# A change to a kernel

A Trainium2 kernel in Tile for eight cores. Each change is traced through the code before it is run; then its result is given, and at the end why.

## The inputs

From the reference program:

~~~python
kernel_name = 'mk_cond_resid_d2_seqx_r8_57bb48'
~~~

The reference program's inputs, by name, type and shape, before any split over the cores:

~~~text
x: bfloat16 [128, 32, 128]
cond_8: bfloat16 [128, 8]
L0_cond_W_base: bfloat16 [128, 128]
L0_cond_b_base: bfloat16 [128]
L0_cond_As: bfloat16 [8, 16, 128]
L0_cond_Bs: bfloat16 [8, 128, 16]
L1_cond_skill_gate: bfloat16 [8, 128, 512]
L1_cond_skill_up: bfloat16 [8, 128, 512]
L1_cond_skill_down: bfloat16 [8, 512, 128]
L1_cond_shared_gate: bfloat16 [128, 512]
L1_cond_shared_up: bfloat16 [128, 512]
L1_cond_shared_down: bfloat16 [512, 128]
~~~

## The kernel

This version passes the check below.

~~~python
import ml_dtypes
import numpy as np
import concourse.bass as bass
import concourse.tile as tile
from concourse import mybir
from concourse.dve_ops import TENSOR_TENSOR_REDUCE
from concourse.masks import make_identity
BF = mybir.dt.bfloat16
F32 = mybir.dt.float32
I32 = mybir.dt.int32
U32 = mybir.dt.uint32
U16 = mybir.dt.uint16
ACT = mybir.ActivationFunctionType
ALU = mybir.AluOpType
AX = mybir.AxisListType
ET = mybir.EngineType
R8 = ("core_a", "core_b", "hbm")
NS = 129
def input_shard_spec():
    return {"x": (R8, None, None), "cond_8": (R8, None)}
def _table():
    t = np.zeros((16, 192), np.float32)
    for s in range(16):
        t[s, 0:128] = 8.0 * ((np.arange(128) % 16) == s)
        t[s, 128:144] = s < np.arange(16)
        t[s, 128 + s] = -100.0
        t[s, 144] = 2.0 * s
    t[:, 145:153] = np.arange(8)
    t[:, 153:161] = 16 * np.arange(8) + 100
    t[:, 161:177] = np.arange(16) - 100
    return t.astype(ml_dtypes.bfloat16)
def kernel(tc: tile.TileContext, ins: dict, outs: list) -> None:
    nc = tc.nc
    out = outs[0]
    x, cond = ins["x"], ins["cond_8"]
    table = nc.inline_tensor(_table(), name="route_table")
    with (
        tc.sbuf_pool(name="const", bufs=1) as cp,
        tc.sbuf_pool(name="wts", bufs=1) as wp,
        tc.sbuf_pool(name="act", bufs=1) as ap,
        tc.sbuf_pool(name="work", bufs=3) as kp,
        tc.psum_pool(name="pg", bufs=3) as pg,
        tc.psum_pool(name="pu", bufs=2) as pu,
        tc.psum_pool(name="py", bufs=1) as py,
        tc.manual_schedule(),
    ):
        xtok = ap.tile([128, 4, 128], BF, name="xtok")
        nc.sync.dma_start(out=xtok[:].rearrange("p j f -> p (j f)"),
                          in_=x[:, :, :].rearrange("s t f -> (s t f)").rearrange("(p f) -> p f", p=128))
        as_ = cp.tile([128, 128], BF, name="as_")
        nc.sync.dma_start(out=as_[:], in_=ins["L0_cond_As"][:, :, :].rearrange("e r c -> (e r) c"))
        cond16 = cp.tile([16, 8], BF, name="cond16")
        nc.scalar.dma_start(out=cond16[:], in_=cond[:, :])
        bs = cp.tile([128, 8, 16], BF, name="bs")
        nc.scalar.dma_start(out=bs[:], in_=ins["L0_cond_Bs"][:, :, :].rearrange("e o r -> o e r"))
        nc.scalar.preload_act_table(ACT.Gelu_apprx_tanh)
        ct = cp.tile([16, 192], BF, name="ct")
        nc.gpsimd.dma_start(out=ct[:], in_=table[:, :])
        ident = cp.tile([128, 128], BF, name="ident")
        make_identity(nc, ident[:])
        wb = cp.tile([128, 128], BF, name="wb")
        nc.gpsimd.dma_start(out=wb[:], in_=ins["L0_cond_W_base"][:, :])
        bb = cp.tile([128, 1], BF, name="bb")
        nc.gpsimd.dma_start(out=bb[:], in_=ins["L0_cond_b_base"][:].rearrange("(p o) -> p o", o=1))
        sg = wp.tile([128, 512], BF, name="sg")
        su = wp.tile([128, 512], BF, name="su")
        sd = wp.tile([128, 4, 128], BF, name="sd")
        WG = [wp.tile([128, 2, 512], BF, name=f"wg{j}") for j in range(4)]
        WU = [wp.tile([128, 2, 512], BF, name=f"wu{j}") for j in range(4)]
        WD = [wp.tile([128, 2, 4, 128], BF, name=f"wd{j}") for j in range(4)]
        def ldg(t, n, j):
            nc.sync.dma_start(out=t[j][:], in_=ins[n][2 * j:2 * j + 2].rearrange("e h i -> h e i"))
        def ldd(j):
            nc.sync.dma_start(out=WD[j][:].rearrange("p e c h -> p e (c h)"),
                              in_=ins["L1_cond_skill_down"][2 * j:2 * j + 2].rearrange("e (p c) h -> p e (c h)", c=4))
        nc.sync.dma_start(out=sg[:], in_=ins["L1_cond_shared_gate"][:, :])
        ldg(WG, "L1_cond_skill_gate", 0)
        nc.sync.dma_start(out=su[:], in_=ins["L1_cond_shared_up"][:, :])
        ldg(WU, "L1_cond_skill_up", 0)
        nc.sync.dma_start(out=sd[:], in_=ins["L1_cond_shared_down"][:, :].rearrange("(p c) h -> p c h", c=4))
        ldd(0)
        for j in range(1, 4):
            ldg(WG, "L1_cond_skill_gate", j)
            ldg(WU, "L1_cond_skill_up", j)
            ldd(j)
        zz = cp.tile([128, 512], BF, name="zz")
        nc.vector.memset(zz[:], 0.0)
        ones = cp.tile([16, 128], F32, name="ones")
        nc.vector.memset(ones[:], 1.0)
        oneb = cp.tile([16, 128], BF, name="oneb")
        nc.vector.memset(oneb[:], 1.0)
        xbuf = ap.tile([128, 3, 512], BF, name="xbuf")
        nc.gpsimd.memset(xbuf[:, 0, :].bitcast(F32), 0.0)
        nc.gpsimd.memset(xbuf[:, 2, :].bitcast(F32), 0.0)
        x1T = xbuf[:, 1, :]
        YP, YR, YE = 776 * 2, NS * 16, 520 * 2
        yall = ap.tile([128, YP + 2 * YR + YE], BF, name="yall")
        nc.vector.memset(yall[:, 0:YP].bitcast(F32), 0.0)
        nc.vector.memset(yall[:, YP + 2 * YR:].bitcast(F32), 0.0)
        nc.gpsimd.memset(yall[:, YP:YP + 2 * YR].bitcast(F32), 0.0)
        ybuf = [yall[:, YP + YR * h:YP + YR * h + YR] for h in range(2)]
        regs = {}
        for en, vs in ((nc.tensor, (1, 2, 4, 8, 32)), (nc.scalar, (1, 2, 4, 256)), (nc.vector, (1, 4, 16, 256))):
            regs[en.engine] = {v: en.to_reg(v) for v in vs}
        wm = pu.tile([128, 1024], F32, name="wm", tag="u")
        def warm(n, w=512):
            for i in range(n):
                nc.tensor.matmul(wm[:, 0:w], lhsT=zz[:, 0:128], rhs=zz[:, 0:w], start=True, stop=True)
        warm(4)
        cf = cp.tile([16, 8], F32, name="cf")
        nc.vector.tensor_copy(cf[:], cond16[:])
        crep = cp.tile([16, 8, 16], BF, name="crep")
        nc.vector.tensor_copy(crep[:], cond16[:].unsqueeze(2).to_broadcast([16, 8, 16]))
        m8 = cp.tile([16, 8], F32, name="m8")
        nc.vector.max(out=m8[:], in_=cf[:])
        ix = cp.tile([16, 8], U32, name="ix")
        nc.vector.max_index(out=ix[:], in_max=m8[:], in_values=cf[:])
        dd = cp.tile([16, 2], F32, name="dd")
        nc.vector.tensor_sub(dd[:, 0:1], m8[:, 0:1], m8[:, 1:2])
        nc.vector.tensor_sub(dd[:, 1:2], m8[:, 1:2], m8[:, 0:1])
        ixf = cp.tile([16, 2], F32, name="ixf")
        nc.vector.tensor_copy(ixf[:], ix[:, 0:2])
        tp = pg.tile([128, 4, 128], BF, name="tp", tag="g")
        for j in range(4):
            nc.tensor.transpose(tp[:, j, :], xtok[:, j, :], ident[:])
        pr = pg.tile([128, 512], F32, name="pr", tag="g")
        nc.tensor.matmul(pr[:, 16:32], lhsT=crep[:].rearrange("s e r -> s (e r)"), rhs=ident[0:16, 0:16], start=True, stop=True)
        tq = pg.tile([128, 3, 128], BF, name="tq", tag="g")
        l0w = cp.tile([128, 3, 128], BF, name="l0w")
        nc.tensor.transpose(tq[:, 0, :], as_[:], ident[:])
        nc.scalar.copy(l0w[:, 0, :], tq[:, 0, :])
        xT = ap.tile([128, 128, 4], BF, name="xT")
        nc.vector.tensor_copy(xT[:, 0:64, :].rearrange("p t j -> p j t"), tp[:, :, 0:64])
        nc.scalar.copy(xT[:, 64:128, :].rearrange("p t j -> p j t"), tp[:, :, 64:128])
        xTh = [xT[:, 64 * i:64 * i + 64, :].rearrange("p t j -> p (t j)") for i in range(2)]
        w2 = cp.tile([128, 16], F32, name="w2")
        nc.vector.tensor_scalar_mul(w2[:], pr[:, 16:32], 2.0)
        ph = pu.tile([128, 2, 512], F32, name="ph", tag="u")
        warm(1, 256)
        for i in range(2):
            nc.tensor.matmul(ph[:, 0, 256 * i:256 * i + 256], lhsT=l0w[:, 0, :], rhs=xTh[i], start=True, stop=True)
        nc.tensor.transpose(tq[:, 2, :], wb[:], ident[:])
        nc.tensor.transpose(tq[:, 1, :], bs[:].rearrange("o e r -> o (e r)"), ident[:])
        nc.scalar.copy(l0w[:, 1:3, :], tq[:, 1:3, :])
        mk = cp.tile([16, 2, 8], BF, name="mk")
        nc.vector.tensor_tensor(out=mk[:], in0=ct[:, 145:153].unsqueeze(1).to_broadcast([16, 2, 8]),
                                in1=ixf[:].unsqueeze(2).to_broadcast([16, 2, 8]), op=ALU.is_equal)
        mm = cp.tile([16, 8], BF, name="mm")
        nc.vector.tensor_add(mm[:], mk[:, 0, :], mk[:, 1, :])
        nc.tensor.matmul(pr[0:16, 0:8], lhsT=ct[:, 128:144], rhs=mm[:], start=True, stop=True)
        nc.tensor.matmul(pr[:, 8:16], lhsT=oneb[:], rhs=mm[:], start=True, stop=True)
        hts = ap.tile([128, 16, 32], BF, name="hts")
        for i in range(2):
            nc.vector.tensor_tensor(out=hts[:, 8 * i:8 * i + 8, :], in0=ph[:, 0, 256 * i:256 * i + 256].rearrange("p (s t) -> p s t", t=32),
                                    in1=w2[:, 8 * i:8 * i + 8].unsqueeze(2).to_broadcast([128, 8, 32]), op=ALU.mult)
        bbf = cp.tile([128, 1], F32, name="bbf")
        nc.scalar.copy(bbf[:], bb[:])
        oo = cp.tile([16, 8, 16], BF, name="oo")
        nc.vector.tensor_tensor(out=oo[:], in0=pr[0:16, 0:8].unsqueeze(2).to_broadcast([16, 8, 16]),
                                in1=ct[:, 161:177].unsqueeze(1).to_broadcast([16, 8, 16]), op=ALU.is_equal)
        cnt = cp.tile([1, 24], I32, name="cnt")
        nc.vector.tensor_scalar(out=cnt[:, 0:8], in0=pr[0:1, 8:16], scalar1=1.0, scalar2=None, op0=ALU.max)
        nc.vector.tensor_scalar(out=cnt[:, 8:16], in0=pr[0:1, 8:16], scalar1=1.0, scalar2=16.0, op0=ALU.max, op1=ALU.mult)
        nc.vector.tensor_scalar(out=cnt[:, 16:24], in0=pr[0:1, 8:16], scalar1=1.0, scalar2=64.0, op0=ALU.max, op1=ALU.mult)
        warm(2, 256)
        main0 = pg.tile([128, 256], F32, name="main0", tag="g")
        pi = py.tile([128, 512], F32, name="pi", tag="y")
        xl = cp.tile([16, 8], BF, name="xl")
        xi = cp.tile([128, 8], U16, name="xi")
        for i in range(2):
            o = main0[:] if i == 0 else ph[:, 1, 0:256]
            nc.tensor.matmul(o, lhsT=ident[:], rhs=xTh[i], start=True, stop=False)
            nc.tensor.matmul(o, lhsT=l0w[:, 2, :], rhs=xTh[i], start=False, stop=False)
            nc.tensor.matmul(o, lhsT=l0w[:, 1, :], rhs=hts[:, 8 * i:8 * i + 8, :].rearrange("p s t -> p (s t)"), start=False, stop=True)
            nc.scalar.activation(out=x1T[:, 256 * i:256 * i + 256], in_=o, func=ACT.Identity, bias=bbf[:], scale=1.0)
            if i == 0:
                for e in range(8):
                    nc.tensor.matmul(pi[0:16, 16 + e:17 + e], lhsT=oo[:, e, :], rhs=ct[:, 144:145], start=True, stop=True)
                nc.vector.tensor_copy(xl[:], pi[0:16, 16:24])
        nc.tensor.matmul(pi[:, 0:8], lhsT=ct[:, 0:128], rhs=xl[:], start=True, stop=True)
        nc.vector.tensor_copy(xi[:], pi[:, 0:8])
        th = cp.tile([16, 2], F32, name="th")
        nc.scalar.activation(out=th[:], in_=dd[:], func=ACT.Tanh, scale=0.5)
        xs = ap.tile([128, 8, 16, 32], BF, name="xs")
        for j in range(4):
            nc.gpsimd.indirect_copy(xs[:, 2 * j:2 * j + 2].rearrange("p e s t -> p (e s t)").bitcast(F32).rearrange("p (n t) -> p n t", t=16),
                                    x1T.bitcast(F32).rearrange("p (s t) -> p s t", t=16), xi[:, 2 * j:2 * j + 2], i_know_this_is_slow=True)
        def loads(eng_type, lo, hi):
            _, vals = nc.values_load_multi_w_load_instructions(
                cnt[0:1, lo:hi], engines=[eng_type], min_val=1, max_val=1024,
                skip_runtime_bounds_check_because="counts are clamped to 1..16 where they are computed")
            return vals
        pe_r, pe_o, ac_i, ac_o, dv_i, dv_o, dv_y, dv_w = [], [], [], [], [], [], [], []
        def pe_shapes():
            r = regs[ET.PE]
            pc = loads(ET.PE, 0, 16)
            for e in range(0, 8, 2):
                sr_ = [nc.tensor.shape_register(2 * e + i) for i in range(4)]
                one = (r[1], r[1])
                nc.tensor.move_shape(sr_, [sh for d in range(2) for sh in (
                    [(r[1], r[2]), (r[4], r[8]), (r[32], pc[e + d]), one], [(r[1], pc[8 + e + d]), one, one, one])])
                pe_r.extend([sr_[0], sr_[2]])
                pe_o.extend([sr_[1], sr_[3]])
        def act_shapes():
            r = regs[ET.Activation]
            acv = loads(ET.Activation, 8, 16)
            for e in range(0, 8, 2):
                sr_ = [nc.scalar.shape_register(2 * e + i) for i in range(4)]
                one = (r[1], r[1])
                nc.scalar.move_shape(sr_, [sh for d in range(2) for sh in (
                    [(r[1], acv[e + d]), (r[256], r[2]), one, one], [(r[4], acv[e + d]), (r[1], r[2]), one, one])])
                ac_i.extend([sr_[0], sr_[2]])
                ac_o.extend([sr_[1], sr_[3]])
        def dve_shapes():
            r = regs[ET.DVE]
            dvv = loads(ET.DVE, 0, 24)
            for e in range(8):
                rg = [nc.vector.shape_register(4 * e + i) for i in range(4)]
                one = (r[1], r[1])
                nc.vector.move_shape(rg, [[(r[256], r[4]), (r[1], dvv[8 + e]), one, one], [(r[1], dvv[16 + e]), one, one, one],
                                          [(r[1], dvv[8 + e]), one, one, one], [(0, r[16]), (r[1], dvv[e]), one, one]])
                dv_i.append(rg[0])
                dv_o.append(rg[1])
                dv_y.append(rg[2])
                dv_w.append(rg[3])
        hs = ap.tile([128, 4, 512], BF, name="hs")
        def shared_gu(cc):
            u = pu.tile([128, 2, 512], F32, name="u_s", tag="u")
            ge = kp.tile([128, 2, 512], BF, name="ge_s", tag="ge")
            for k in range(2):
                g = pg.tile([128, 512], F32, name="g_s", tag="g")
                nc.tensor.matmul(g[:], lhsT=sg[:, bass.ds(2 * cc + k, 128, step=4)], rhs=x1T, start=True, stop=True)
                nc.scalar.activation(out=ge[:, k, :], in_=g[:], func=ACT.Gelu_apprx_tanh)
            for k in range(2):
                nc.tensor.matmul(u[:, k, :], lhsT=su[:, bass.ds(2 * cc + k, 128, step=4)], rhs=x1T, start=True, stop=True)
            return u, ge
        def shared_mul(cc, u, ge):
            for k in range(2):
                nc.vector.tensor_tensor(out=hs[:, 2 * cc + k, :], in0=ge[:, k, :], in1=u[:, k, :], op=ALU.mult)
        us0, ge0 = shared_gu(0)
        wk = cp.tile([16, 2], F32, name="wk")
        nc.vector.tensor_scalar(out=wk[:], in0=th[:], scalar1=0.5, scalar2=0.5, op0=ALU.mult, op1=ALU.add)
        sr = cp.tile([16, 8], F32, name="sr")
        nc.vector.tensor_add(sr[:], pr[0:16, 0:8], ct[:, 153:161])
        pd = cp.tile([16, 2, 8], F32, name="pd")
        nc.vector.tensor_tensor(out=pd[:], in0=mk[:], in1=sr[:].unsqueeze(1).to_broadcast([16, 2, 8]), op=ALU.mult)
        sid = cp.tile([16, 2], F32, name="sid")
        nc.vector.reduce_sum(out=sid[:], in_=pd[:], axis=AX.X)
        sidb = cp.tile([16, 2], BF, name="sidb")
        nc.vector.tensor_copy(sidb[:], sid[:])
        pw = cp.tile([16, 2, 8], F32, name="pw")
        nc.vector.tensor_tensor(out=pw[:], in0=mk[:], in1=wk[:].unsqueeze(2).to_broadcast([16, 2, 8]), op=ALU.mult)
        we = cp.tile([16, 8], F32, name="we")
        nc.vector.tensor_add(we[:], pw[:, 0, :], pw[:, 1, :])
        wt = cp.tile([16, 8, 16], F32, name="wt")
        nc.vector.tensor_tensor(out=wt[:], in0=oo[:], in1=we[:].unsqueeze(2).to_broadcast([16, 8, 16]), op=ALU.mult)
        nc.tensor.matmul(pi[:, 8:10], lhsT=ct[:, 0:128], rhs=sidb[:], start=True, stop=True)
        nc.tensor.matmul(pi[:, 128:256], lhsT=ones[:], rhs=wt[:].rearrange("p a b -> p (a b)"), start=True, stop=True)
        ciA = cp.tile([128, 2], U16, name="ciA")
        nc.vector.tensor_scalar(out=ciA[:], in0=pi[:, 8:10], scalar1=768.0, scalar2=None, op0=ALU.min)
        ciB = cp.tile([128, 2], U16, name="ciB")
        nc.vector.tensor_scalar(out=ciB[:], in0=pi[:, 8:10], scalar1=-760.0, scalar2=0.0, op0=ALU.add, op1=ALU.max)
        ws = cp.tile([128, 128], F32, name="ws")
        nc.vector.tensor_copy(ws[:], pi[:, 128:256])
        shared_mul(0, us0, ge0)
        us1, ge1 = shared_gu(1)
        shared_mul(1, us1, ge1)
        pe_shapes()
        act_shapes()
        dve_shapes()
        x1v = x1T.rearrange("p (t h j) -> p h j t", h=2, j=2)
        hsv = hs[:].rearrange("p c (t h j) -> p c h j t", h=2, j=2)
        acc = py.tile([128, 2, 256], F32, name="acc", tag="y")
        base = ap.tile([128, 2, 256], F32, name="base")
        def base_mm():
            for h in range(2):
                for j in range(2):
                    nc.tensor.matmul(acc[:, h, 128 * j:128 * j + 128], lhsT=x1v[:, h, j], rhs=ident[:], start=(h == 0 and j == 0), stop=False, skip_group_check=True)
            for h in range(2):
                for j in range(2):
                    for c in range(4):
                        nc.tensor.matmul(acc[:, h, 128 * j:128 * j + 128], lhsT=hsv[:, c, h, j], rhs=sd[:, c, :], start=False, stop=(c == 3), skip_group_check=True)
            nc.scalar.copy(base[:], acc[:])
        units = [(e, h) for e in range(8) for h in range(2)]
        G, U, GE, HH, Y = {}, {}, {}, {}, {}
        def rhs(i):
            e, h = units[i]
            return xs[:, e].rearrange("p s (q h j) -> p h s q j", h=2, j=2)[:, h].shape_from_register(pe_r[e])
        def mm_g(i, cc):
            e, h = units[i]
            G[i, cc] = pg.tile([128, 2, 256], F32, name="g_e", tag="g")
            for k in range(2):
                nc.tensor.matmul(G[i, cc][:, k, :].shape_from_register(pe_o[e]), lhsT=WG[e // 2][:, e % 2, bass.ds(2 * cc + k, 128, step=4)],
                                 rhs=rhs(i), start=True, stop=True)
        def mm_u(i):
            e, h = units[i]
            U[i] = pu.tile([128, 4, 256], F32, name="u_e", tag="u")
            for c in range(4):
                nc.tensor.matmul(U[i][:, c, :].shape_from_register(pe_o[e]), lhsT=WU[e // 2][:, e % 2, bass.ds(c, 128, step=4)],
                                 rhs=rhs(i), start=True, stop=True)
        def gelu(i):
            e, h = units[i]
            GE[i] = kp.tile([128, 256, 4], BF, name="ge_e", tag="ge")
            for cc in range(2):
                nc.scalar.activation(out=GE[i][:, :, 2 * cc:2 * cc + 2].rearrange("p f k -> p k f").shape_from_register(ac_o[e]),
                                     in_=G[i, cc][:].shape_from_register(ac_i[e]), func=ACT.Gelu_apprx_tanh)
        def mul(i):
            e, h = units[i]
            HH[i] = kp.tile([128, 4, 256], BF, name="hh", tag="hh")
            nc.vector.custom_op(TENSOR_TENSOR_REDUCE, out=HH[i][:].rearrange("p c f -> p f c").shape_from_register(dv_i[e]),
                                in0=U[i][:].rearrange("p c f -> p f c").shape_from_register(dv_i[e]),
                                in1=GE[i][:].rearrange("p f c -> p (f c)").shape_from_register(dv_o[e]), s0=0.0, s1=1.0)
        def mm_d(i):
            e, h = units[i]
            for c in range(4):
                nc.tensor.matmul(yps[:, h, :].shape_from_register(pe_o[e]), lhsT=WD[e // 2][:, e % 2, c, :],
                                 rhs=HH[i][:, c, :].shape_from_register(pe_o[e]), start=(c == 0), stop=(c == 3))
        def yev(i):
            e, h = units[i]
            o = 16 * (16 * e + (1 if e >= 6 else 0))
            nc.vector.custom_op(TENSOR_TENSOR_REDUCE, out=ybuf[h][:, o:o + 256].shape_from_register(dv_y[e]),
                                in0=ws[:, 16 * e:16 * e + 16].unsqueeze(2).to_broadcast([128, 16, 16]).shape_from_register(dv_w[e]),
                                in1=yps[:, h, :].shape_from_register(dv_y[e]), s0=0.0, s1=1.0)
        yg = [ap.tile([128, 2, 32, 16], BF, name=f"yg{h}") for h in range(2)]
        def ygather(h, b):
            sl = ybuf[h][:, 1536 * b:1552 + 512 * b]
            nc.gpsimd.indirect_copy(yg[h][:, b].rearrange("p n t -> p (n t)").bitcast(F32).rearrange("p (n t) -> p n t", t=8),
                                    sl.bitcast(F32).rearrange("p (s t) -> p s t", t=8), (ciB if b else ciA)[:], i_know_this_is_slow=True)
        def combine(fin, h, b):
            v = yg[h][:, b].rearrange("p (k s) (q j) -> p k j (s q)", k=2, j=2)
            for j in range(2):
                for k in range(2):
                    nc.tensor.matmul(fin[:, 128 * j:128 * j + 128], lhsT=v[:, k, j], rhs=ident[:], start=(b == 0 and j == 0 and k == 0),
                                     stop=(b == 1 and k == 1), skip_group_check=True)
        n = len(units)
        mm_g(0, 0)
        mm_g(0, 1)
        base_mm()
        yps = py.tile([128, 2, 256], F32, name="yps", tag="y")
        mm_u(0)
        fin = {}
        for i in range(n):
            gelu(i)
            mul(i)
            if i > 0:
                yev(i - 1)
            if i + 1 < n:
                mm_g(i + 1, 0)
                mm_u(i + 1)
                mm_g(i + 1, 1)
            mm_d(i)
            if 12 <= i < 14:
                ygather(i - 12, 0)
        yev(n - 1)
        osb = ap.tile([128, 2, 256], BF, name="osb")
        every = [ap.tile([128, 8, 256], BF, name=f"every{h}") for h in range(2)]
        fin = [pg.tile([128, 512], F32, name=f"fin{h}", tag="g") for h in range(2)]
        for h in range(2):
            combine(fin[h], h, 0)
        for h in range(2):
            ygather(h, 1)
            combine(fin[h], h, 1)
            nc.vector.tensor_tensor(out=osb[:, h, :], in0=fin[h][:, 0:256], in1=base[:, h, :], op=ALU.add)
        with tc.collective(replica_groups=[list(range(8))], shared_outs=[every[0][:], every[1][:]], sems=2) as cc:
            for h in range(2):
                cc.remote_dma_broadcast_einops(every[h][:], osb[:, h, :], remote_sem=cc.sems[h], repeat="R p f -> S p R f")
            for h in range(2):
                cc.wait_inc(cc.sems[h], 16, acquire=[every[h][:]])
        ov = out[:, :, :].rearrange("b t f -> (b t f)").rearrange("(r p h f) -> h p r f", r=8, p=128, h=2)
        for h in range(2):
            nc.sync.dma_start(out=ov[h], in_=every[h][:])
~~~

## The check

Each version is built for the chip and then run in the instruction-level simulator with its race detector on. The run must end, and the outputs must be finite and agree with the reference within bounds. A version can fail by a data race, a semaphore race, a deadlock, NaN or inf, wrong values, a read of memory that it has not written, or a refusal by the build. The simulator fills memory that was never written with NaN and refuses most reads of bytes that still belong to an earlier tile. Tile gives a tile its slot at its first write; tiles of one tag take their slots in the order in which the code first writes them, while other ready work may be reordered; a deadlock over slots is found when the kernel is built. The race detector takes semaphore waits and drains, with what follows from them, as order. Queue order serves between TensorE's matmuls and transposes, except in the row-tile case below; on another engine it does not order a compute instruction's write after an earlier compute instruction's read, whatever the distance. It also counts as data races, when nothing orders them, two engines on one PSUM bank and 32-partition quadrant, reads included; two matmuls from different row tiles of one tiling mode into one bank and quadrant; and two Pool instructions in which different Q7 cores both read or both write the same 16 partitions, the cores being counted from each operand's start partition. A wait on an engine's compute instruction covers its earlier compute instructions. Most reads of SBUF or PSUM bytes last written under another tensor's name are refused, padding included.

## Change 1, to the kernel above

~~~diff
--- before.py
+++ after.py
@@ -99,14 +99,15 @@
         nc.vector.memset(yall[:, YP + 2 * YR:].bitcast(F32), 0.0)
         nc.gpsimd.memset(yall[:, YP:YP + 2 * YR].bitcast(F32), 0.0)
         ybuf = [yall[:, YP + YR * h:YP + YR * h + YR] for h in range(2)]
-        regs = {}
-        for en, vs in ((nc.tensor, (1, 2, 4, 8, 32)), (nc.scalar, (1, 2, 4, 256)), (nc.vector, (1, 4, 16, 256))):
-            regs[en.engine] = {v: en.to_reg(v) for v in vs}
         wm = pu.tile([128, 1024], F32, name="wm", tag="u")
         def warm(n, w=512):
             for i in range(n):
                 nc.tensor.matmul(wm[:, 0:w], lhsT=zz[:, 0:128], rhs=zz[:, 0:w], start=True, stop=True)
         warm(4)
+        warm(1, 256)
+        regs = {}
+        for en, vs in ((nc.tensor, (1, 2, 4, 8, 32)), (nc.scalar, (1, 2, 4, 256)), (nc.vector, (1, 4, 16, 256))):
+            regs[en.engine] = {v: en.to_reg(v) for v in vs}
         cf = cp.tile([16, 8], F32, name="cf")
         nc.vector.tensor_copy(cf[:], cond16[:])
         crep = cp.tile([16, 8, 16], BF, name="crep")
@@ -135,13 +136,15 @@
         xTh = [xT[:, 64 * i:64 * i + 64, :].rearrange("p t j -> p (t j)") for i in range(2)]
         w2 = cp.tile([128, 16], F32, name="w2")
         nc.vector.tensor_scalar_mul(w2[:], pr[:, 16:32], 2.0)
-        ph = pu.tile([128, 2, 512], F32, name="ph", tag="u")
-        warm(1, 256)
+        ph = [pu.tile([128, 1024], F32, name="ph0", tag="u"), pg.tile([128, 256], F32, name="ph1", tag="g")]
+        warm(2, 256)
         for i in range(2):
-            nc.tensor.matmul(ph[:, 0, 256 * i:256 * i + 256], lhsT=l0w[:, 0, :], rhs=xTh[i], start=True, stop=True)
+            nc.tensor.matmul(ph[i][:, 0:256], lhsT=l0w[:, 0, :], rhs=xTh[i], start=True, stop=True)
         nc.tensor.transpose(tq[:, 2, :], wb[:], ident[:])
         nc.tensor.transpose(tq[:, 1, :], bs[:].rearrange("o e r -> o (e r)"), ident[:])
         nc.scalar.copy(l0w[:, 1:3, :], tq[:, 1:3, :])
+        th = cp.tile([16, 2], F32, name="th")
+        nc.scalar.activation(out=th[:], in_=dd[:], func=ACT.Tanh, scale=0.5)
         mk = cp.tile([16, 2, 8], BF, name="mk")
         nc.vector.tensor_tensor(out=mk[:], in0=ct[:, 145:153].unsqueeze(1).to_broadcast([16, 2, 8]),
                                 in1=ixf[:].unsqueeze(2).to_broadcast([16, 2, 8]), op=ALU.is_equal)
@@ -150,25 +153,41 @@
         nc.tensor.matmul(pr[0:16, 0:8], lhsT=ct[:, 128:144], rhs=mm[:], start=True, stop=True)
         nc.tensor.matmul(pr[:, 8:16], lhsT=oneb[:], rhs=mm[:], start=True, stop=True)
         hts = ap.tile([128, 16, 32], BF, name="hts")
-        for i in range(2):
-            nc.vector.tensor_tensor(out=hts[:, 8 * i:8 * i + 8, :], in0=ph[:, 0, 256 * i:256 * i + 256].rearrange("p (s t) -> p s t", t=32),
+        def hscale(i):
+            nc.vector.tensor_tensor(out=hts[:, 8 * i:8 * i + 8, :], in0=ph[i][:, 0:256].rearrange("p (s t) -> p s t", t=32),
                                     in1=w2[:, 8 * i:8 * i + 8].unsqueeze(2).to_broadcast([128, 8, 32]), op=ALU.mult)
+        hscale(0)
+        hscale(1)
         bbf = cp.tile([128, 1], F32, name="bbf")
         nc.scalar.copy(bbf[:], bb[:])
         oo = cp.tile([16, 8, 16], BF, name="oo")
         nc.vector.tensor_tensor(out=oo[:], in0=pr[0:16, 0:8].unsqueeze(2).to_broadcast([16, 8, 16]),
                                 in1=ct[:, 161:177].unsqueeze(1).to_broadcast([16, 8, 16]), op=ALU.is_equal)
+        wk = cp.tile([16, 2], F32, name="wk")
+        nc.vector.tensor_scalar(out=wk[:], in0=th[:], scalar1=0.5, scalar2=0.5, op0=ALU.mult, op1=ALU.add)
+        sr = cp.tile([16, 8], F32, name="sr")
+        nc.vector.tensor_add(sr[:], pr[0:16, 0:8], ct[:, 153:161])
         cnt = cp.tile([1, 24], I32, name="cnt")
         nc.vector.tensor_scalar(out=cnt[:, 0:8], in0=pr[0:1, 8:16], scalar1=1.0, scalar2=None, op0=ALU.max)
         nc.vector.tensor_scalar(out=cnt[:, 8:16], in0=pr[0:1, 8:16], scalar1=1.0, scalar2=16.0, op0=ALU.max, op1=ALU.mult)
         nc.vector.tensor_scalar(out=cnt[:, 16:24], in0=pr[0:1, 8:16], scalar1=1.0, scalar2=64.0, op0=ALU.max, op1=ALU.mult)
-        warm(2, 256)
+        pw = cp.tile([16, 2, 8], F32, name="pw")
+        nc.vector.tensor_tensor(out=pw[:], in0=mk[:], in1=wk[:].unsqueeze(2).to_broadcast([16, 2, 8]), op=ALU.mult)
+        pd = cp.tile([16, 2, 8], F32, name="pd")
+        nc.vector.tensor_tensor(out=pd[:], in0=mk[:], in1=sr[:].unsqueeze(1).to_broadcast([16, 2, 8]), op=ALU.mult)
+        we = cp.tile([16, 8], F32, name="we")
+        nc.vector.tensor_add(we[:], pw[:, 0, :], pw[:, 1, :])
+        sid = cp.tile([16, 2], BF, name="sid")
+        with nc.allow_low_precision(reason="slot ids are integers below 128: exact in bf16"):
+            nc.vector.tensor_reduce(out=sid[:], in_=pd[:], axis=AX.X, op=ALU.add)
+        wt = cp.tile([16, 8, 16], F32, name="wt")
+        warm(1, 256)
         main0 = pg.tile([128, 256], F32, name="main0", tag="g")
         pi = py.tile([128, 512], F32, name="pi", tag="y")
         xl = cp.tile([16, 8], BF, name="xl")
         xi = cp.tile([128, 8], U16, name="xi")
         for i in range(2):
-            o = main0[:] if i == 0 else ph[:, 1, 0:256]
+            o = main0[:] if i == 0 else ph[0][:, 512:768]
             nc.tensor.matmul(o, lhsT=ident[:], rhs=xTh[i], start=True, stop=False)
             nc.tensor.matmul(o, lhsT=l0w[:, 2, :], rhs=xTh[i], start=False, stop=False)
             nc.tensor.matmul(o, lhsT=l0w[:, 1, :], rhs=hts[:, 8 * i:8 * i + 8, :].rearrange("p s t -> p (s t)"), start=False, stop=True)
@@ -177,10 +196,17 @@
                 for e in range(8):
                     nc.tensor.matmul(pi[0:16, 16 + e:17 + e], lhsT=oo[:, e, :], rhs=ct[:, 144:145], start=True, stop=True)
                 nc.vector.tensor_copy(xl[:], pi[0:16, 16:24])
+                nc.vector.tensor_tensor(out=wt[:], in0=oo[:], in1=we[:].unsqueeze(2).to_broadcast([16, 8, 16]), op=ALU.mult)
         nc.tensor.matmul(pi[:, 0:8], lhsT=ct[:, 0:128], rhs=xl[:], start=True, stop=True)
+        nc.tensor.matmul(pi[:, 8:10], lhsT=ct[:, 0:128], rhs=sid[:], start=True, stop=True)
         nc.vector.tensor_copy(xi[:], pi[:, 0:8])
-        th = cp.tile([16, 2], F32, name="th")
-        nc.scalar.activation(out=th[:], in_=dd[:], func=ACT.Tanh, scale=0.5)
+        nc.tensor.matmul(pi[:, 128:256], lhsT=ones[:], rhs=wt[:].rearrange("p a b -> p (a b)"), start=True, stop=True)
+        ciA = cp.tile([128, 2], U16, name="ciA")
+        nc.vector.tensor_scalar(out=ciA[:], in0=pi[:, 8:10], scalar1=768.0, scalar2=None, op0=ALU.min)
+        ciB = cp.tile([128, 2], U16, name="ciB")
+        nc.vector.tensor_scalar(out=ciB[:], in0=pi[:, 8:10], scalar1=-760.0, scalar2=0.0, op0=ALU.add, op1=ALU.max)
+        ws = cp.tile([128, 128], F32, name="ws")
+        nc.vector.tensor_copy(ws[:], pi[:, 128:256])
         xs = ap.tile([128, 8, 16, 32], BF, name="xs")
         for j in range(4):
             nc.gpsimd.indirect_copy(xs[:, 2 * j:2 * j + 2].rearrange("p e s t -> p (e s t)").bitcast(F32).rearrange("p (n t) -> p n t", t=16),
@@ -224,55 +250,14 @@
                 dv_y.append(rg[2])
                 dv_w.append(rg[3])
         hs = ap.tile([128, 4, 512], BF, name="hs")
-        def shared_gu(cc):
-            u = pu.tile([128, 2, 512], F32, name="u_s", tag="u")
-            ge = kp.tile([128, 2, 512], BF, name="ge_s", tag="ge")
-            for k in range(2):
-                g = pg.tile([128, 512], F32, name="g_s", tag="g")
-                nc.tensor.matmul(g[:], lhsT=sg[:, bass.ds(2 * cc + k, 128, step=4)], rhs=x1T, start=True, stop=True)
-                nc.scalar.activation(out=ge[:, k, :], in_=g[:], func=ACT.Gelu_apprx_tanh)
-            for k in range(2):
-                nc.tensor.matmul(u[:, k, :], lhsT=su[:, bass.ds(2 * cc + k, 128, step=4)], rhs=x1T, start=True, stop=True)
-            return u, ge
-        def shared_mul(cc, u, ge):
-            for k in range(2):
-                nc.vector.tensor_tensor(out=hs[:, 2 * cc + k, :], in0=ge[:, k, :], in1=u[:, k, :], op=ALU.mult)
-        us0, ge0 = shared_gu(0)
-        wk = cp.tile([16, 2], F32, name="wk")
-        nc.vector.tensor_scalar(out=wk[:], in0=th[:], scalar1=0.5, scalar2=0.5, op0=ALU.mult, op1=ALU.add)
-        sr = cp.tile([16, 8], F32, name="sr")
-        nc.vector.tensor_add(sr[:], pr[0:16, 0:8], ct[:, 153:161])
-        pd = cp.tile([16, 2, 8], F32, name="pd")
-        nc.vector.tensor_tensor(out=pd[:], in0=mk[:], in1=sr[:].unsqueeze(1).to_broadcast([16, 2, 8]), op=ALU.mult)
-        sid = cp.tile([16, 2], F32, name="sid")
-        nc.vector.reduce_sum(out=sid[:], in_=pd[:], axis=AX.X)
-        sidb = cp.tile([16, 2], BF, name="sidb")
-        nc.vector.tensor_copy(sidb[:], sid[:])
-        pw = cp.tile([16, 2, 8], F32, name="pw")
-        nc.vector.tensor_tensor(out=pw[:], in0=mk[:], in1=wk[:].unsqueeze(2).to_broadcast([16, 2, 8]), op=ALU.mult)
-        we = cp.tile([16, 8], F32, name="we")
-        nc.vector.tensor_add(we[:], pw[:, 0, :], pw[:, 1, :])
-        wt = cp.tile([16, 8, 16], F32, name="wt")
-        nc.vector.tensor_tensor(out=wt[:], in0=oo[:], in1=we[:].unsqueeze(2).to_broadcast([16, 8, 16]), op=ALU.mult)
-        nc.tensor.matmul(pi[:, 8:10], lhsT=ct[:, 0:128], rhs=sidb[:], start=True, stop=True)
-        nc.tensor.matmul(pi[:, 128:256], lhsT=ones[:], rhs=wt[:].rearrange("p a b -> p (a b)"), start=True, stop=True)
-        ciA = cp.tile([128, 2], U16, name="ciA")
-        nc.vector.tensor_scalar(out=ciA[:], in0=pi[:, 8:10], scalar1=768.0, scalar2=None, op0=ALU.min)
-        ciB = cp.tile([128, 2], U16, name="ciB")
-        nc.vector.tensor_scalar(out=ciB[:], in0=pi[:, 8:10], scalar1=-760.0, scalar2=0.0, op0=ALU.add, op1=ALU.max)
-        ws = cp.tile([128, 128], F32, name="ws")
-        nc.vector.tensor_copy(ws[:], pi[:, 128:256])
-        shared_mul(0, us0, ge0)
-        us1, ge1 = shared_gu(1)
-        shared_mul(1, us1, ge1)
         pe_shapes()
         act_shapes()
         dve_shapes()
         x1v = x1T.rearrange("p (t h j) -> p h j t", h=2, j=2)
         hsv = hs[:].rearrange("p c (t h j) -> p c h j t", h=2, j=2)
-        acc = py.tile([128, 2, 256], F32, name="acc", tag="y")
         base = ap.tile([128, 2, 256], F32, name="base")
         def base_mm():
+            acc = pg.tile([128, 2, 256], F32, name="acc", tag="g")
             for h in range(2):
                 for j in range(2):
                     nc.tensor.matmul(acc[:, h, 128 * j:128 * j + 128], lhsT=x1v[:, h, j], rhs=ident[:], start=(h == 0 and j == 0), stop=False, skip_group_check=True)
@@ -281,7 +266,7 @@
                     for c in range(4):
                         nc.tensor.matmul(acc[:, h, 128 * j:128 * j + 128], lhsT=hsv[:, c, h, j], rhs=sd[:, c, :], start=False, stop=(c == 3), skip_group_check=True)
             nc.scalar.copy(base[:], acc[:])
-        units = [(e, h) for e in range(8) for h in range(2)]
+        units = [("s", 0), ("s", 1)] + [(e, h) for e in range(8) for h in range(2)]
         G, U, GE, HH, Y = {}, {}, {}, {}, {}
         def rhs(i):
             e, h = units[i]
@@ -289,34 +274,53 @@
         def mm_g(i, cc):
             e, h = units[i]
             G[i, cc] = pg.tile([128, 2, 256], F32, name="g_e", tag="g")
+            if e == "s":
+                nc.tensor.matmul(G[i, cc][:].rearrange("p k f -> p (k f)"), lhsT=sg[:, bass.ds(2 * h + cc, 128, step=4)], rhs=x1T, start=True, stop=True)
+                return
             for k in range(2):
                 nc.tensor.matmul(G[i, cc][:, k, :].shape_from_register(pe_o[e]), lhsT=WG[e // 2][:, e % 2, bass.ds(2 * cc + k, 128, step=4)],
                                  rhs=rhs(i), start=True, stop=True)
         def mm_u(i):
             e, h = units[i]
             U[i] = pu.tile([128, 4, 256], F32, name="u_e", tag="u")
+            if e == "s":
+                for k in range(2):
+                    nc.tensor.matmul(U[i][:, 2 * k:2 * k + 2, :].rearrange("p k f -> p (k f)"), lhsT=su[:, bass.ds(2 * h + k, 128, step=4)], rhs=x1T, start=True, stop=True)
+                return
             for c in range(4):
                 nc.tensor.matmul(U[i][:, c, :].shape_from_register(pe_o[e]), lhsT=WU[e // 2][:, e % 2, bass.ds(c, 128, step=4)],
                                  rhs=rhs(i), start=True, stop=True)
-        def gelu(i):
-            e, h = units[i]
-            GE[i] = kp.tile([128, 256, 4], BF, name="ge_e", tag="ge")
-            for cc in range(2):
-                nc.scalar.activation(out=GE[i][:, :, 2 * cc:2 * cc + 2].rearrange("p f k -> p k f").shape_from_register(ac_o[e]),
-                                     in_=G[i, cc][:].shape_from_register(ac_i[e]), func=ACT.Gelu_apprx_tanh)
+        def gelu(i, cc):
+            e, h = units[i]
+            if cc == 0:
+                GE[i] = kp.tile([128, 256, 4], BF, name="ge_e", tag="ge")
+            if e == "s":
+                nc.scalar.activation(out=GE[i][:].rearrange("p f c -> p (f c)")[:, 512 * cc:512 * cc + 512],
+                                     in_=G[i, cc][:].rearrange("p k f -> p (k f)"), func=ACT.Gelu_apprx_tanh)
+                return
+            nc.scalar.activation(out=GE[i][:, :, 2 * cc:2 * cc + 2].rearrange("p f k -> p k f").shape_from_register(ac_o[e]),
+                                 in_=G[i, cc][:].shape_from_register(ac_i[e]), func=ACT.Gelu_apprx_tanh)
         def mul(i):
             e, h = units[i]
+            if e == "s":
+                nc.vector.tensor_tensor(out=hs[:, 2 * h:2 * h + 2, :].rearrange("p c f -> p (c f)"), in0=GE[i][:].rearrange("p f c -> p (f c)"),
+                                        in1=U[i][:].rearrange("p c f -> p (c f)"), op=ALU.mult)
+                return
             HH[i] = kp.tile([128, 4, 256], BF, name="hh", tag="hh")
             nc.vector.custom_op(TENSOR_TENSOR_REDUCE, out=HH[i][:].rearrange("p c f -> p f c").shape_from_register(dv_i[e]),
                                 in0=U[i][:].rearrange("p c f -> p f c").shape_from_register(dv_i[e]),
                                 in1=GE[i][:].rearrange("p f c -> p (f c)").shape_from_register(dv_o[e]), s0=0.0, s1=1.0)
         def mm_d(i):
             e, h = units[i]
+            if e == "s":
+                return
             for c in range(4):
                 nc.tensor.matmul(yps[:, h, :].shape_from_register(pe_o[e]), lhsT=WD[e // 2][:, e % 2, c, :],
                                  rhs=HH[i][:, c, :].shape_from_register(pe_o[e]), start=(c == 0), stop=(c == 3))
         def yev(i):
             e, h = units[i]
+            if e == "s":
+                return
             o = 16 * (16 * e + (1 if e >= 6 else 0))
             nc.vector.custom_op(TENSOR_TENSOR_REDUCE, out=ybuf[h][:, o:o + 256].shape_from_register(dv_y[e]),
                                 in0=ws[:, 16 * e:16 * e + 16].unsqueeze(2).to_broadcast([128, 16, 16]).shape_from_register(dv_w[e]),
@@ -335,22 +339,28 @@
         n = len(units)
         mm_g(0, 0)
         mm_g(0, 1)
-        base_mm()
+        mm_u(0)
+        mm_g(1, 0)
+        mm_u(1)
         yps = py.tile([128, 2, 256], F32, name="yps", tag="y")
-        mm_u(0)
-        fin = {}
         for i in range(n):
-            gelu(i)
+            for cc in range(2):
+                gelu(i, cc)
             mul(i)
-            if i > 0:
-                yev(i - 1)
+            if i >= 2:
+                yev(i - 2)
             if i + 1 < n:
-                mm_g(i + 1, 0)
-                mm_u(i + 1)
                 mm_g(i + 1, 1)
+            if i + 2 < n:
+                mm_g(i + 2, 0)
+                mm_u(i + 2)
             mm_d(i)
-            if 12 <= i < 14:
-                ygather(i - 12, 0)
+            if i == 9:
+                base_mm()
+            if units[i] == (6, 1):
+                ygather(0, 0)
+                ygather(1, 0)
+        yev(n - 2)
         yev(n - 1)
         osb = ap.tile([128, 2, 256], BF, name="osb")
         every = [ap.tile([128, 8, 256], BF, name=f"every{h}") for h in range(2)]
~~~

### Trace

1. Hunks, in order.
 - `regs` setup moves below `warm(4)`, and a `warm(1, 256)` on `wm` is added.
 - `ph` becomes `ph[0]` (tag u, 2 banks) and `ph[1]` (tag g, 1 bank). `th` moves up.
 - `hscale` replaces the `hts` loop. `wk`, `sr`, `pw`, `pd`, `we`, `sid` (now bf16) and `wt` move up.
 - The second residual half goes to `ph[0][:, 512:768]`.
 - The `pi[:, 8:10]` and `pi[:, 128:256]` matmuls, `ciA`, `ciB` and `ws` move up.
 - `shared_gu` and `shared_mul` are removed; the shared expert becomes units 0 and 1 of 18.
 - `acc` moves from tag y to tag g, and `base_mm()` moves to the end of trip 9.
 - `gelu` takes `cc`, matmuls run further ahead, and `yev` lags by two units. The gathers sit at unit (6,1).

2. PSUM total: pg has 3 slots of one bank, pu 2 of two banks, py 1 of one bank, which is 8 banks. `acc` is 2*256*4 = 2048 bytes, so it fits one g slot. Space closes.

3. `ph[0][:, 512:768]` starts at byte 2048, the second bank of that tile, so it does not share a bank with `ph[0][:, 0:256]`. Its flags are start on the identity matmul, then none, so the sum is kept. `ph[1]` is written at 0:256 and read by `hscale(1)` at 0:256.

4. Early g order: tp, pr, tq, ph1, main0, G[0,0], G[0,1], G[1,0]. ph1 needs tp's release by the two `xT` copies, coded earlier. pr's last readers (`oo`, `sr`, `cnt`) are coded before main0. tq is released by the `l0w` copy, also coded before main0. ph1 is released by `hscale(1)` and main0 by the first Identity activation, both coded before G[0,0]. No cycle here.

5. Tag u: wm, ph0, U[0], U[1]. wm's last use is the `warm(1, 256)` before main0; ph0's last read is the second Identity activation. In the loop U[i+2] takes U[i]'s slot after `mul(i)`, coded just before. Tag y: pi then yps; pi's readers all come earlier in the code.

6. Does bf16 `sid` lose bits? The selected value is rank - 100 + 16e + 100, below 128, and the others are multiplied by zero. The sum has two integer terms along with zeros per chosen slot separately, so it is exact; `nc.allow_low_precision` covers the builder's check. (The reduction is over e, with one nonzero term.)

7. The `pi[:, 8:10]` matmul now precedes the read of `pi[:, 0:8]`. `start=True` clears bits over the bank, not data, as the Trainium skill says of PSUM; every matmul there is a single complete group, and Tile orders same-bank accesses of two engines. Values hold.

8. Shared units: `GE[i]` flattens to 1024 elements, written as two halves of 512. `U[i]` gets `2 * k:2 * k + 2`, 512 fp32, one bank each. `hs[:, 2 * h:2 * h + 2, :]` flattens to 1024, so chunk 2h+cc pairs gate and up alike. One operand is PSUM and one is SBUF, which is legal.

9. `yev` lag: at trip i, `yev(i - 2)` is coded before `mm_d(i)`, both on half h of `yps`, so the overwrite follows the read. `mm_d(i)`'s start only clears bits in the other half; that group has already ended. Trips 2 and 3 return for "s", and `yev(16)`, `yev(17)` come after the loop.

10. Gather at unit (6,1), i = 15: the slice for b=0 covers columns 0:1552, slots 0 to 96, experts 0 to 5 with one zero slot. `yev(13)` is (5,1) and runs at trip 15 before the gathers. Complete.

11. Main loop, tag g. Trip 0: `gelu(0, 0)` and `gelu(0, 1)` release two tiles; G[1,1] and G[2,0] take their slots, with G[1,0] still held. So a trip ends with three live tiles: (i+1,0), (i+1,1), (i+2,0). That is exactly `bufs=3`.

12. Trip 9: G[10,0] was written in trip 8; this trip writes G[10,1] and G[11,0]. All three slots are full when `base_mm()` creates `acc`, a fourth tile of the tag. Which release can serve it? The earliest is G[10,0], read only by `gelu(10, 0)`, coded in trip 10.

13. What stands before `gelu(10, 0)` on ScalarE? `nc.scalar.copy(base[:], acc[:])`, the end of `base_mm`, coded in trip 9. That copy reads `acc`, whose first matmul needs the slot that `gelu(10, 0)` frees. With ScalarE in code order the chain is: acc matmul, gelu(10, 0), base copy, acc matmul. It closes on itself.

14. Could reordering break it? `gelu(10, 0)` is otherwise ready and could go ahead of the blocked copy if ScalarE's order were free. The kernel opens `tc.manual_schedule()`, whose name points to code order per engine; the Trainium skill does not say. In the earlier version `acc` used tag y, and only two g tiles were live at `base_mm()`, so its passing did not depend on such a reordering.

15. After the loop, the fins take slots of G tiles already read by the last gelus, with no further cycle. `every` and the collective are untouched.

16. Ranking: values, banks and gather coverage close. The remaining fault is the slot cycle at trip 9 between `acc` and the ScalarE copy, which the build would find. The uncertainty is whether the builder may hoist `gelu(10, 0)`. The forecast is a deadlock over tag g.

Verdict before the run: it deadlocks (chance of passing: 27 in 100).

### Result

The version deadlocked.

~~~text
concourse.bass_interp.DeadlockException: Deadlock detected!
Tile acc_647 (needed by I-648, InstMatmult from kernel.py::263) is waiting for a slot of tag 'g' of pool 'pg' (bufs=3); all of that tag's slots are held by g_e_614, g_e_632, g_e_635.
If the tiles on a line above must be live at the same time, raise bufs= for their tag or give some of them another tag.
Core 0, ins I-649, InstMatmult from kernel.py::263 deadlocked waiting for instruction I-648, InstMatmult from kernel.py::263 to start in instruction I-649
Core 0, ins I-650, InstMatmult from kernel.py::263 deadlocked waiting for instruction I-649, InstMatmult from kernel.py::263 to start in instruction I-650
Core 0, ins I-652, InstMatmult from kernel.py::267 deadlocked waiting for instruction I-648, InstMatmult from kernel.py::263 to start in instruction I-652
Core 0, ins I-652, InstMatmult from kernel.py::267 deadlocked waiting for instruction I-650, InstMatmult from kernel.py::263 to start in instruction I-652
Core 0, ins I-652, InstMatmult from kernel.py::267 deadlocked waiting for instruction I-651, InstMatmult from kernels/tile_own_d
~~~

## Trying a fix

Steps 12 and 13 found it: acc_647, needed by I-648 at line 263, waits on tag 'g', whose bufs=3 slots are held by g_e_614, g_e_632 and g_e_635, likely G[10,0], G[10,1] and G[11,0]. The base copy must precede G[11,0].

~~~diff
--- before.py
+++ after.py
@@ -352,10 +352,10 @@
             if i + 1 < n:
                 mm_g(i + 1, 1)
+            if i == 9:
+                base_mm()
             if i + 2 < n:
                 mm_g(i + 2, 0)
                 mm_u(i + 2)
             mm_d(i)
-            if i == 9:
-                base_mm()
             if units[i] == (6, 1):
                 ygather(0, 0)
~~~

At the new place only G[10,0] and G[10,1] are live, so acc takes the slot left by gelu(9, 1). G[11,0] then waits for the base copy, which ScalarE runs before gelu(10, 0). Bank count and values are unchanged. The risks are slots handed out in strict rotation, where G[11,0] would wait for G[10,0], and a second fault hidden until now; both look less likely than a pass. Chance of passing: 85 in 100.

The patched version passed the check.

The run confirms that one `acc` tile fits on tag g beside G[10,0] and G[10,1]; the patched version was not run on a chip. The patch cures the fault but gives up the run-ahead of `mm_g(11, 0)` and `mm_u(11)` over the base matmuls. "The base copy must precede G[11,0]" is too strong: by the code, issuing only the copy after `gelu(10, 0)` in trip 10 would also open the cycle. Strict rotation of the slots was no risk of a deadlock either: `G[11,0]` would wait for `gelu(10, 0)`, which stands behind the base copy but needs nothing coded from `mm_g(11, 0)` on.

## Why change 1 failed

The deciding rule is that a new tile of a full tag waits for a holder's last reader, so that reader cannot stand, on an in-order engine, behind an instruction that needs the new tile. It follows from the slot rules of the check and from the code order under `tc.manual_schedule()`. Before the change `acc` took its slot from tag y, so no gelu of a later unit had to free one for it.

On a chip. The build stops while the instructions are being ordered, so no program exists and nothing reaches a chip.

The trace in hindsight. Steps 11 to 13 decided it, and they hold.

Step 6 is false in "The sum has two integer terms": `mk` picks one expert per choice, so each sum over e has at most one nonzero term, as the step's own parenthesis says. Its conclusion that the bf16 `sid` is exact stands.

Step 14 left open whether the gelu could be moved ahead of the copy; the deadlock settles that it was not. The patched version passed with the run-ahead, the lag of `yev` and the gathers of the change in place, so steps 9 and 10 are borne out for the check.

To carry over. When a tile is moved to a tag whose slots a run-ahead loop already fills, list the live tiles at its first write and check that the instruction freeing the next slot does not stand, on its in-order engine, behind an instruction that waits for the new tile, directly or through others.
